# A change to a kernel

A Trainium2 kernel in raw Bass. Each change is traced through the code before it is run; then its result is given, and at the end why.

## The inputs

The reference program's inputs, by name, type and shape:

~~~text
x: float32 [8, 256, 256]
ctx_2048: float32 [8, 64, 256]
mask_BxS2_bk0: bool [8, 64]
L0_attn_A_factors: float32 [5, 2, 2]
L0_attn_W_b_rank: float32 [256, 64]
L0_attn_W_b_state: float32 [64, 32]
L0_attn_W_c_rank: float32 [32, 64]
L0_attn_W_c_model: float32 [64, 256]
L0_attn_D_vec: float32 [256]
L0_ffn_gate_w: float32 [1024, 256]
L0_ffn_gate_b: float32 [1024]
L0_ffn_val_w: float32 [1024, 256]
L0_ffn_val_b: float32 [1024]
L0_ffn_out_w: float32 [256, 1024]
L0_ffn_out_b: float32 [256]
L1_attn_W_in: float32 [256, 768]
L1_attn_b_in: float32 [768]
L1_attn_W_out: float32 [256, 256]
L1_attn_b_out: float32 [256]
L1_xattn_wq: float32 [256, 2048]
L1_xattn_wk: float32 [256, 512]
L1_xattn_wv: float32 [256, 512]
L1_xattn_wo: float32 [2048, 256]
L1_xattn_wk_ctx: float32 [256, 512]
L1_xattn_wv_ctx: float32 [256, 512]
L1_xattn_q_norm_w: float32 [128]
L1_xattn_k_norm_w: float32 [128]
L1_ffn_weight: float32 [256, 256]
L1_ffn_scale: float32 [256]
L1_ffn_expert_masks: float32 [32, 256, 256]
L1_ffn_router_w: float32 [32, 256]
~~~

## The kernel

This version passes the check below. Parts that the changes do not touch are left out, as marked.

~~~python
import numpy as np
import concourse.bass as bass
from concourse import mybir
from contextlib import ExitStack
B, S, D = 8, 256, 256
P = 128
J, C = S // P, D // P
T = 64
R, NS = 64, 32
LV = 5
HID = 1024
HC = HID // P
NH, DH = 16, 16
XH, XG, XD = 16, 4, 128
# ... lines 15 to 18 left out
STARTS = ((0, 128, 256, 448), (0, 256, 512, 832))
# ... lines 20 to 31 left out
MIX, CROSS, FFN, SELF, HYBRID, MOE = range(6)
def decoder_kernel(nc, I, out, rows, results):
    F32, BF, U8, U32 = mybir.dt.float32, mybir.dt.bfloat16, mybir.dt.uint8, mybir.dt.uint32
    ALU, ACT, AX = mybir.AluOpType, mybir.ActivationFunctionType, mybir.AxisListType
    ds = bass.ds
    with ExitStack() as ctx:
# ... lines 38 to 41 left out
        X = sb("X", [P, B, J, D])
        ident = sb("ident", [P, P])
# ... lines 44 to 63 left out
        gam = sb("gam", [P, 3])
# ... lines 65 to 67 left out
        bqk = sb("bqk", [P, 4])
        b_v = sb("b_v", [P, D])
        b_o = sb("b_o", [P, D])
        hmask = sb("hmask", [P, P // DH])
        causal = sb("causal", [P, J, S])
# ... lines 73 to 101 left out
        unmagic = sb("unmagic", [P, 1])
        eCT = sb("eCT", [P, C, T])
        arena = sb("arena", [P, 8448])
        small = sb("small", [P, 512])
        def cut(at, shape, dt=F32, src=arena):
# ... lines 107 to 118 left out
        PS = ctx.enter_context(nc.psum_tensor("PS", [P, 8, 512], F32))
        def bank(n, k=1):
            return PS[:, n:n + k, :].rearrange("p b n -> p (b n)")
# ... lines 122 to 130 left out
        s_x = sem("s_x")
# ... lines 132 to 134 left out
        s_xt = sem("s_xt")
# ... lines 136 to 147 left out
        c_ap, c_q, c_r, c_rs, c_xb = (sem(n) for n in ("c_ap", "c_q", "c_r", "c_rs", "c_xb"))
        c_g, c_v, c_si, c_h, c_s = (sem(n) for n in ("c_g", "c_v", "c_si", "c_h", "c_s"))
        c_hr, c_t, c_ht, c_o, c_y = (sem(n) for n in ("c_hr", "c_t", "c_ht", "c_o", "c_y"))
# ... lines 151 to 188 left out
        def over_parities(eng, body):
            body(0, 0, 2)
            body(1, 1, 2)
            with eng.Fori(0, B // 2 - 2) as n:
                body(2 * n + 2, 0, 2)
                body(2 * n + 3, 1, 2)
            body(B - 2, 0, 1)
            body(B - 1, 1, 0)
# ... lines 197 to 201 left out
        def after(eng, s, value):
            if type(value) is not int or value > 0:
                eng.wait_ge(s, value)
# ... lines 205 to 209 left out
        ternaries = cut(0, (3 * C * HID,), BF, early)
        wstage = EW[:, :, :].rearrange("p e n -> p (e n)").bitcast(F32)[:, 0:3 * C * HID]
        spare = EW[:, :, :].rearrange("p e n -> p (e n)").bitcast(F32)
        mring = cut(0, (4, C * D), F32, spare); ering = cut(2048, (4, C * D), BF, spare)
        experts_dram = results.rearrange("(e p) d -> e p d", p=P).bitcast(BF)
        bSC = cut(5120, (J, T)); bP = cut(5248, (J, T)); bPT = cut(5376, (S,))
        junk = cut(0, (C * HID // B,))
# ... lines 217 to 223 stand in the diff
        c_cur = small[:, 460:468].rearrange("p (a k) -> p a k", a=2)
        g_row = small[:, 468:500]; g_any = small[:, 500:501]; g_low = small[:, 501:502]; g_last = small[:, 502:503]
        g_half = small[:, 504:506]; g_both = small[:, 506:508]; g_unit = small[:, 508:509]
        dQ = cut(0, (2, 2, S)); dK = cut(1024, (2, 2, 2, S)); dP = cut(3072, (2, 4, 3 * P))
        dV = cut(6400, (2, J, NH, 2 * DH)); dY = cut(6912, (J, D), F32, spare)
        dPT = cut(0, (2, 4, 3 * P), F32, early); dOT = cut(3072, (C, S), F32, early); dR = cut(3584, (S,), F32, early)
        d_ones = cut(7424, (2, 2 * DH), F32, spare); d_mask = cut(7488, (P,), BF, spare)
        d_neg = small[:, 32:48].rearrange("p (a j r) -> p a j r", a=2, j=2)
        d_half = small[:, 48:50]; d_bq = small[:, 50:52]
# ... lines 233 to 237 left out
        eXT = cut(5632, (2, C, T + S), F32, spare)
# ... lines 239 to 243 left out
        eOT = cut(0, (XH, S), F32, early)
        e_ks = small[:, 112:124].rearrange("p (a b) -> p a b", a=3)
        e_kp = small[:, 124:136].rearrange("p (a b) -> p a b", a=3)
        e_rks = small[:, 136:148].rearrange("p (a b) -> p a b", a=3)
        e_q2 = small[:, 148:156].rearrange("p (a b) -> p a b", a=2)
        e_q3 = small[:, 440:448].rearrange("p (a b) -> p a b", a=2)
        e_rqs = small[:, 432:440].rearrange("p (a b) -> p a b", a=2)
        e_max = small[:, 164:168]
        e_neg = small[:, 168:176].rearrange("p (a b) -> p a b", a=2)
        e_sum = small[:, 176:184].rearrange("p (a b) -> p a b", a=2)
        e_inv = small[:, 184:188]
# ... lines 255 to 258 left out
        before = cut(7424, (P,), BF); onesb = cut(7488, (P,), BF)
# ... lines 260 to 265 left out
        f_m8 = small[:, 192:208].rearrange("p (a b) -> p a b", a=2)
        f_i8 = small[:, 208:224].bitcast(U32).rearrange("p (a b) -> p a b", a=2)
        f_if_ = small[:, 224:226]; f_neg = small[:, 226:228]
        f_sm = small[:, 232:248]; f_w = small[:, 248:264]
        f_slot = small[:, 264:280]; f_slotu = small[:, 280:296].bitcast(U32)
        f_tiles = small[0:NE, 296:297]; f_incl = small[0:NE, 297:298]
        f_ex = small[0:1, 304:304 + TILES]; f_exu = small[0:1, 368:368 + TILES].bitcast(U32)
        mark = {}
        @block.vector
        def _(dve):
            count = [0]
            def const(ins, name=None):
                count[0] += 1
                ins.then_inc(s_c, 1)
                dve.wait_ge(s_c, count[0])
                if name:
                    mark[name] = count[0]
            def ln_stats(phase, b):
# ... lines 284 to 288 left out
                if phase == FFN:
                    after(dve, c_ap, b)
                for j in range(J):
                    last = dve.bn_stats(st[:, j, :], tokens(b, j))
# ... lines 293 to 297 left out
            def tokens(b, j):
                return X[:, ds(b, 1), j, :].rearrange("p a d -> p (a d)")
            def batch(b):
                return X[:, ds(b, 1), :, :].rearrange("p a j d -> p (a j) d")
            def ln_apply(phase, b):
# ... lines 303 to 305 left out
                for j in range(J):
                    last = dve.tensor_scalar(XN[:, j, :], tokens(b, j), mv[:, j, 0:1], rstd[:, j:j + 1],
                                             ALU.subtract, ALU.mult)
                last.then_inc(s_xn, 1)
            def prepare(b, par):
                dve.wait_ge(c_ap, b + 1)
                dve.tensor_reduce(c_gx, XN[:, :, :], AX.X, ALU.max, apply_absolute_value=True).then_inc(c_q, 1)
                dve.wait_ge(c_q, 3 * b + 1)
                dve.tensor_scalar(c_gx, c_gx, 1e-5, 1.0 / 127, ALU.max, ALU.mult).then_inc(c_q, 1)
                dve.wait_ge(c_q, 3 * b + 2)
                dve.wait_ge(s_xn, FFN * B + b)
                dve.wait_ge(c_r, b + 1)
                for k in range(2):
                    dve.tensor_scalar(c_cur[:, par, 2 * k:2 * k + 2], c_gx, gam[:, k:k + 1], None, ALU.mult)
                dve.reciprocal(c_sx, c_gx).then_inc(c_q, 1)
            def bias_rows():
# ... lines 322 to 325 left out
                dve.tensor_reduce(g_any, g_row[:, 0:9], AX.X, ALU.add)
                dve.tensor_reduce(g_low, g_row[:, 3:9], AX.X, ALU.add, negate=True)
                dve.tensor_reduce(g_last, g_row[:, 6:9], AX.X, ALU.add, negate=True)
                const(dve.tensor_reduce(g_unit, g_both, AX.X, ALU.add))
                const(dve.tensor_scalar(biasF, biasF, g_unit, None, ALU.mult))
                const(dve.tensor_copy(biasV, biasF))
                const(dve.scalar_tensor_tensor(biasF, biasV, g_low, biasF, ALU.mult, ALU.add))
                const(dve.tensor_copy(biasV, biasF))
                const(dve.scalar_tensor_tensor(biasF, biasV, g_last, biasF, ALU.mult, ALU.add))
                const(dve.tensor_scalar(biasB, biasF, g_any, None, ALU.mult), "bias")
            def ternary(dst, src, scale):
                const(dve.tensor_scalar(src, src, scale, MAGIC, ALU.mult, ALU.add))
# ... lines 338 to 340 left out
            const(dve.tensor_copy(identb[:, :], ident[:, :]), "identb")
            for lv in range(LV):
                v = [fly[:, k, :].rearrange("r (a i c) -> r a i c", i=2, c=2 ** (LV - 1 - lv))
                     for k in (lv % 2, (lv + 1) % 2)]
                for o in range(2):
                    f = 4 * lv + o
                    const(dve.tensor_scalar(v[1][:, :, o, :], v[0][:, :, 0, :], factors[:, f:f + 1], None, ALU.mult))
                    const(dve.scalar_tensor_tensor(v[1][:, :, o, :], v[0][:, :, 1, :], factors[:, f + 2:f + 3],
                                                   v[1][:, :, o, :], ALU.mult, ALU.add), "fly")
# ... lines 350 to 355 left out
            for c in range(C):
                const(dve.tensor_copy(mix[:, c, :], PS[:, 3 + c, 0:D]))
                const(dve.scalar_tensor_tensor(mix[:, c, c * P:(c + 1) * P], ident[:, :], dvec[:, c:c + 1],
                                               PS[:, 3 + c, c * P:(c + 1) * P], ALU.mult, ALU.add), "mix")
# ... lines 360 to 362 left out
            const(dve.tensor_reduce(valid[:, :], mask[:, :, :], AX.X, ALU.max))
            def mixer(b, nxt):
# ... lines 365 to 367 left out
                dve.tensor_tensor(batch(b), batch(b), bank(1).rearrange("p (j d) -> p j d", j=J), ALU.add)\
# ... lines 369 to 371 left out
            const(dve.tensor_reduce(wsum[:, :], wpart[:, :, :], AX.X, ALU.add), "wsum")
            dve.wait_ge(s_ps, 1)
            const(dve.tensor_scalar(gam[:, :], PS[:, 7, 0:3], 1.0 / (D * HID), 1e-5, ALU.mult, ALU.max))
            const(dve.reciprocal(rgam[:, :], gam[:, :]))
            def clip(b, k):
# ... lines 377 to 380 left out
                dve.tensor_scalar(w, w, -1.0, MAGIC, ALU.max, ALU.add).then_inc(s_clip, 1)
            def read_out(b):
                dve.wait_ge(b_o2, b + 1)
                dve.tensor_tensor(batch(b), batch(b), bank(3).rearrange("p (j d) -> p j d", j=J), ALU.add)\
                    .then_inc(s_x, 1)
            def cross(b):
                last = type(b) is int and b == B - 1
# ... lines 388 to 390 left out
                dve.scalar_tensor_tensor(bSC, PS[:, 1, 0:J * T].rearrange("p (j t) -> p j t", j=J),
                                         1.0 / 16, bc(mbias[:, ds(b, 1), :], [P, J, T]),
                                         ALU.mult, ALU.add).then_inc(b_c, 1)
                dve.wait_ge(b_c, b + 1)
                dve.tensor_reduce(b_nm, bSC, AX.X, ALU.max, negate=True).then_inc(b_m, 1)
                if type(b) is not int or b > 0:
                    read_out(b - 1)
                if not last:
                    ln_stats(*((FFN, 0) if type(b) is int and b == B - 2 else (CROSS, b + 2)))
# ... lines 400 to 417 left out
            ln_stats(FFN, 1)
            read_out(B - 1)
            def widen(b, j, par):
                u = J * b + j
                dve.wait_ge(c_si, u + 1)
                dve.wait_ge(c_v, u + 1)
# ... lines 424 to 467 stand in the diff
                    for m in range(2):
                        last = dve.tensor_scalar(dK[:, par, e, m, :], PS[:, 7, m * S:(m + 1) * S],
                                                 bqk[:, 2 + m:3 + m], d_half[:, e:e + 1], ALU.add, ALU.mult)
                last.then_inc(d_k, 1)
            def self_values(b, par):
                dve.wait_ge(d_pl, b + 1)
                src = bank(7).rearrange("p (j h e d) -> p j h e d", j=J, e=2, d=DH)
                dst = dV[:, par].rearrange("p j (h e) (f d) -> p j h e f d", e=2, f=2)
                bias = b_v[:, :].rearrange("p (h e d) -> p h e d", e=2, d=DH)
                for e in range(2):
                    last = dve.tensor_tensor(dst[:, :, :, e, e, :], src[:, :, :, e, :],
                                             bc(bias[:, :, e, :].unsqueeze(1), [P, J, NH // 2, DH]), ALU.add)
                last.then_inc(d_vv, 1)
            def self_normalise(b, m):
                dve.wait_ge(d_pv, 4 * b + 2 * m + 2)
                after(dve, d_o, 2 * b + m)
                dve.reciprocal(dR, PS[:, 6, S:2 * S]).then_inc(d_r, 1)
                dve.wait_ge(d_r, 2 * b + m + 1)
                after(dve, d_y, b)
                dve.tensor_tensor(dOT[:, m, :], PS[:, 6, 0:S], dR, ALU.mult).then_inc(d_o, 1)
            def self_finish(b):
                dve.wait_ge(d_y, b + 1)
                dve.wait_ge(s_x, SELF * B + b)
                dve.tensor_tensor(dY, bank(7).rearrange("p (j d) -> p j d", j=J),
                                  bc(b_o[:, :].unsqueeze(1), [P, J, D]), ALU.add).then_inc(d_yb, 1)
                dve.wait_ge(d_yb, b + 1)
                dve.tensor_tensor(batch(b), batch(b), dY, ALU.add).then_inc(s_x, 1)
# ... lines 495 to 499 left out
            def square_key(b, k):
                n = P if k else T
                dve.wait_ge(e_sq, 3 * b + k + 1)
                dve.tensor_reduce(e_ks[0:n, k, :], eKF[0:n, k, :].rearrange("p (g d) -> p g d", g=XG),
                                  AX.X, ALU.add).then_inc(e_ssq, 1)
            def turn_key(b, k):
# ... lines 506 to 512 left out
                else:
# ... lines 514 to 522 left out
                    dve.tensor_tensor(eKF[:, k, :], eKF[:, k, :], eKB[:, k - 1, :], ALU.add).then_inc(e_ka, 1)
# ... lines 524 to 534 left out
            def self_attention(b, par, nxt):
                former = type(b) is not int or b > 0
                more = nxt[0] == SELF
                for i in range(4):
# ... lines 539 to 543 left out
                    for j, (at, n) in enumerate(((0, P), (P, 2 * P))):
                        last = dve.tensor_reduce(d_neg[:, i % 2, j, :], PS[:, 0:4, at:at + n], AX.X, ALU.max,
# ... lines 546 to 558 left out
                        self_finish(b - 1)
                    if i >= 1 or former:
                        self_turned(u - 1, (i - 1) % 4)
                    if i == 3 and not former:
                        tables()
                    if i == 3 and not more:
                        for k in range(3):
# ... lines 566 to 574 stand in the diff
            self_turned(4 * B - 1, 3)
            self_normalise(B - 1, 1)
            self_finish(B - 1)
            def rotate_query(v, i):
                j = i // XG
                dve.wait_ge(e_qs, v + 1)
                after(dve, e_qt, v - 1)
# ... lines 582 to 590 left out
            def finish_query(v, i):
                dve.wait_ge(e_qa, v + 1)
                dve.tensor_tensor(eQA[:, i % 2, :], eQA[:, i % 2, :], eQB[:, i % 2, :], ALU.add).then_inc(e_qb, 1)
# ... lines 594 to 600 left out
            def masked_max(v, i, tiles):
# ... lines 602 to 604 left out
                for t in tiles:
# ... lines 606 to 608 left out
                    dve.tensor_tensor_reduce(probs(i, t), PS[:, 3 + t % 2, 0:n], kmask[:, end - n:end],
                                             1.0, LOWEST, ALU.add, ALU.max, e_max[:, t:t + 1]).then_inc(e_mx, 1)
# ... lines 611 to 629 left out
            def hybrid_finish(b, j):
                dve.wait_ge(e_y, J * b + j + 1)
                dve.tensor_tensor(tokens(b, j), tokens(b, j), PS[:, 2, 0:D], ALU.add)\
                    .then_inc(s_x if j else e_yf, 1)
            def hybrid(b, par, nxt):
                former = type(b) is not int or b > 0
# ... lines 636 to 764 left out
        def _(sp):
            sp.dma_start(X[:, :, :, :], I["x"].rearrange("b (j p) d -> p b j d", p=P)).then_inc(s_lx, 16)
# ... lines 767 to 787 left out
            sp.dma_start(bqk[:, :], I["bqk"]).then_inc(s_l3, 16)
            sp.dma_start(b_v[:, :], I["b_v"].partition_broadcast(P)).then_inc(s_l3, 16)
            sp.dma_start(b_o[:, :], I["b_o"].partition_broadcast(P)).then_inc(s_l3, 16)
            sp.dma_start(hmask[:, :], I["hmask"]).then_inc(s_l3, 16)
            sp.dma_start(causal[:, :, :], I["causal"]).then_inc(s_l3, 16)
# ... lines 793 to 830 left out
            with sp.Fori(0, B) as b:
                sp.wait_ge(s_x, MOE * B + b + 1)
                sp.dma_start(out[ds(b, 1)].rearrange("a (j p) d -> p (a j) d", p=P),
                             X[:, ds(b, 1), :, :].rearrange("p a j d -> p (a j) d")).then_inc(s_out, 16)
            sp.wait_ge(s_out, 16 * B)
        @block.gpsimd
        def _(pool):
# ... lines 838 to 840 left out
            pool.memset(unmagic[:, :], -MAGIC).then_inc(s_pc, 1)
# ... lines 842 to 844 left out
            def rstds(phase, b):
                n = phase * B + b
                held(pool, s_mv, n + 1)
                pool.tensor_scalar(ve[:, :], mv[:, :, 1], LN_EPS, None, ALU.add).then_inc(s_ve, 1)
# ... lines 849 to 853 left out
            def offsets(b):
                pool.tensor_scalar(c_neg, mv[:, :, 0], -1.0, None, ALU.mult).then_inc(c_rs, 1)
                pool.wait_ge(c_rs, 6 * b + 1)
                pool.wait_ge(s_rs, FFN * B + b + 1)
                pool.tensor_tensor(c_off, c_neg, rstd[:, :], ALU.mult).then_inc(c_rs, 1)
            def scale_rows(b):
                held(pool, c_q, 3 * b + 3)
                pool.tensor_copy(c_rb[:, :, 0], c_sx).then_inc(c_rs, 1)
                pool.wait_ge(c_rs, 6 * b + 3)
                pool.tensor_tensor(c_r1, c_sx, c_rb[:, :, 0], ALU.subtract).then_inc(c_rs, 1)
# ... lines 864 to 874 left out
            def out_bias(b):
                pool.wait_ge(c_ap, b + 1)
                pool.tensor_tensor(X[:, ds(b, 1), :, :].rearrange("p a j d -> p (a j) d"),
                                   X[:, ds(b, 1), :, :].rearrange("p a j d -> p (a j) d"),
                                   bc(ffo_b[:, :].unsqueeze(1), [P, J, D]), ALU.add).then_inc(c_xb, 1)
            def ffn(b, par, left):
# ... lines 881 to 889 left out
            pool.memset(cR, 0.0).then_inc(c_r, 1)
# ... lines 891 to 922 left out
            def key_scales(b, k):
                n = P if k else T
                held(pool, e_ssq, 3 * b + k + 1)
                pool.tensor_scalar(e_kp[0:n, k, :], e_ks[0:n, k, :], RMS_EPS * XD, None, ALU.add).then_inc(e_ve, 1)
                pool.wait_ge(e_ve, 3 * b + k + 1)
                pool.tensor_tensor(e_rks[0:n, k, :], e_kp[0:n, k, :], halves[0:n, 0:XG], ALU.pow).then_inc(e_rk, 1)
            def query_scales(v, i):
                after(pool, e_qf, v - 1)
                held(pool, e_qs, v + 1)
                pool.tensor_scalar(e_q3[:, i % 2, :], e_q2[:, i % 2, :], RMS_EPS * XD, None, ALU.add).then_inc(e_qv, 1)
# ... lines 933 to 981 left out
        def _(act):
            def turned_copy(b, par, at):
                act.wait_ge(s_xtp, HYBRID * B + b + 1)
                src = bank(at).rearrange("p (c s) -> p c s", c=C)
                act.activation(eXT[:, par, :, T:T + S], src, ACT.Copy)
                act.activation(eXT[:, par, :, 0:T], src[:, :, S - T:S], ACT.Copy).then_inc(s_xt, 1)
            def xt_copy(nxt, used=(), at=0):
# ... lines 989 to 992 left out
                act.activation(XT[:, :, :].rearrange("p c s -> p (c s)"), bank(at), ACT.Copy).then_inc(s_xt, 1)
# ... lines 994 to 1003 left out
            def applied(b):
                act.wait_ge(s_rs, FFN * B + b + 1)
                act.wait_ge(c_rs, 6 * b + 2)
                act.wait_ge(s_xtp, FFN * B)
                act.wait_ge(s_xn, FFN * B + b)
                for j in range(J):
                    last = act.activation(XN[:, j, :], X[:, ds(b, 1), j, :].rearrange("p a d -> p (a d)"), ACT.Identity,
                                          bias=c_off[:, j:j + 1], scale=rstd[:, j:j + 1])
                last.then_inc(c_ap, 1)
            def rounded(b):
                act.wait_ge(c_q, 3 * b + 3)
                after(act, s_xtp, FFN * B + b)
                act.wait_ge(c_ap, b + 1)
                for j in range(J):
                    last = act.activation(cXQ[:, j, :], XN[:, j, :], ACT.Identity, bias=magic[:, 0:1],
                                          scale=c_sx[:, j:j + 1])
                last.then_inc(s_xn, 1)
# ... lines 1021 to 1028 stand in the diff
                    at = ds(C * HID * k + C * HID // B * b, C * HID // B)
                    act.wait_ge(s_clip, 2 * n + 2)
                    act.activation(ternaries[:, at], wstage[:, at], ACT.Identity, bias=unmagic[:, 0:1])\
                        .then_inc(s_tern, 1)
                if nxt[0] != CROSS:
                    applied(0)
                act.wait_ge(b_m, b + 1)
                act.wait_ge(b_t, b)
                for j in range(J):
                    last = act.activation(bP[:, j, :], bSC[:, j, :], ACT.Exp, bias=b_nm[:, j:j + 1],
# ... lines 1039 to 1046 left out
                act.activation(bPT[0:T, :], PS[0:T, 2, 0:S], ACT.Copy).then_inc(b_tc, 1)
# ... lines 1048 to 1050 left out
            def evict(b, j):
                u = J * b + j
                act.wait_ge(c_t, u + 1)
                after(act, c_o, u)
                act.activation(cHT.rearrange("p a b -> p (a b)"), bank(5, 2), ACT.Identity, bias=unmagic[:, 0:1])\
                    .then_inc(c_ht, 1)
            def gated(b, j, par):
                u = J * b + j
                act.wait_ge(c_g, u + 1)
                act.wait_ge(c_q, 3 * b + 3)
                after(act, c_h, u)
                act.activation(cHS, bank(1, 2), ACT.Silu, scale=c_cur[:, par, j:j + 1]).then_inc(c_si, 1)
            def quantised(b, j):
                u = J * b + j
                act.wait_ge(c_s, 3 * u + 3)
                after(act, c_t, u)
# ... lines 1067 to 1087 stand in the diff
            applied(1)
            gated(0, 0, 0)
            over_parities(act, ffn)
            evict(B - 1, 1)
            act.wait_ge(s_l3, 16 * 7)
            def self_queries(b, par):
                act.wait_ge(d_pq, b + 1)
                for m in range(2):
                    last = act.activation(dQ[:, par, m, :], PS[:, 7, m * S:(m + 1) * S], ACT.Identity,
                                          bias=d_bq[:, m:m + 1], scale=0.25)
                last.then_inc(d_q, 1)
            def self_turned(u, i):
                for r in (0, 1):
                    act.wait_ge(d_t, 4 * u + r + 1)
                    after(act, d_pv, u - 1)
                    act.activation(dPT[:, i % 2, r, :], PS[:, 4 + r, 0:3 * P], ACT.Copy).then_inc(d_pt, 1)
            def raw_keys(b, k, at=2):
# ... lines 1105 to 1107 left out
                act.activation(eKR[0:n, k, :], PS[0:n, at, :], ACT.Copy).then_inc(e_kr, 1)
            def turned_keys(b, par, k, at=2):
# ... lines 1110 to 1112 left out
                act.activation(eKT[:, par, :, start:start + n],
                               PS[:, at, 0:XG * n].rearrange("p (g n) -> p g n", g=XG), ACT.Copy).then_inc(e_kc, 1)
            def context(b):
                after(act, e_v, 3 * b)
                act.activation(eCT[:, :, :], ctxT[:, :, ds(b, 1), :].rearrange("p c a t -> p c (a t)"), ACT.Copy)\
                    .then_inc(e_ct, 1)
            def self_attention(b, par, nxt):
                former = type(b) is not int or b > 0
                more = nxt[0] == SELF
                for i in range(4):
# ... lines 1123 to 1134 left out
                    for r in range(4):
                        act.activation(dP[:, i % 2, r, 0:P], PS[:, r, 0:P], ACT.Exp, bias=d_neg[:, i % 2, 0, r:r + 1])
                        act.activation(dP[:, i % 2, r, P:3 * P], PS[:, r, P:3 * P], ACT.Exp,
                                       bias=d_neg[:, i % 2, 1, r:r + 1]).then_inc(d_e, 1)
# ... lines 1139 to 1156 left out
            def turned_query(v):
                act.wait_ge(e_qt, v + 1)
                after(act, e_s, GH * v)
                act.activation(eQT.rearrange("p (t h q) -> p h t q", t=4, h=GH),
                               PS[:, 2, :].rearrange("p (h t q) -> p h t q", t=4, h=GH), ACT.Copy).then_inc(e_qc, 1)
            def exps(v, i):
# ... lines 1163 to 1165 left out
                for t in range(GH):
                    tile = eP[:, i % 4, STARTS[j][t]:STARTS[j][t] + WIDTHS[j][t]]
                    last = act.activation(tile, tile, ACT.Exp, bias=e_neg[:, i % 2, t:t + 1],
                                          accum_out=e_sum[:, i % 2, t:t + 1])
                last.then_inc(e_e, 1)
            def turned_probs(v):
                act.wait_ge(e_t, v + 1)
                after(act, e_pv, v)
                act.activation(ePT[:, 0:512], PS[:, 5, :], ACT.Copy).then_inc(e_pta, 1)
            def outputs(b, i):
# ... lines 1176 to 1179 left out
                act.activation(eOT[:, GH * g:GH * g + GH, j * P:(j + 1) * P].rearrange("p h (t q) -> p h t q", t=4),
                               PS[:, 0, :].rearrange("p (t h q) -> p h t q", t=4, h=GH), ACT.Copy).then_inc(e_oc, 1)
            def values(b, par, k):
                act.wait_ge(e_v, 3 * b + k + 1)
                if k == 0:
                    act.activation(eVC[par][0:T, :], PS[0:T, 2, :], ACT.Copy)
                    act.activation(eVA[par][T:P, :], PS[T:P, 2, :], ACT.Copy).then_inc(e_vr, 1)
                elif k == 1:
                    act.activation(eVB[par], PS[:, 2, :], ACT.Copy).then_inc(e_vr, 1)
                else:
                    act.activation(eVA[par][0:T, :], PS[0:T, 2, :], ACT.Copy).then_inc(e_vr, 1)
            def hybrid(b, par, nxt):
                former = type(b) is not int or b > 0
                more = nxt[0] == HYBRID
                for i in range(8):
# ... lines 1195 to 1219 left out
                    elif former:
# ... lines 1221 to 1242 left out
            def keep(b):
                act.wait_ge(s_xn, MOE * B + b + 1)
                act.activation(fROW[:, ds(J * b, J), :], XN[:, :, :], ACT.Copy).then_inc(f_row, 1)
            def route(b, nxt):
# ... lines 1247 to 1250 left out
                for j in range(J):
                    last = act.activation(fE[:, j, :], fLG[:, j, :], ACT.Exp, bias=f_neg[:, j:j + 1],
# ... lines 1253 to 1261 left out
            def parts(n):
                for k in range(RING):
# ... lines 1264 to 1266 left out
                    act.activation(sXH[:, k].rearrange("p t n -> p (t n)"), bank(k), ACT.Copy).then_inc(f_xh, 1)
                    act.wait_ge(f_r1, u + 1)
                    act.activation(sXM[:, k].rearrange("p t n -> p (t n)"), sR[:, k, :], ACT.Copy).then_inc(f_xm, 1)
                    if k >= 3:
                        store(k - 3, u - 3)
                    elif type(n) is not int or n > 0:
# ... lines 1273 to 1277 left out
        def _(pe):
            def product(dst, lhs, rhs, first=True, last=True):
                return pe.matmul(dst, lhs, rhs, start=first, stop=last)
            def xt_turn(phase, b, to=0):
                n = phase * B + b
                pe.wait_ge(s_xn, n + 1)
                pe.wait_ge(s_xt, n)
                for c in range(C):
                    for j in range(J):
                        at = c * S + j * P
                        last = pe.transpose(PS[:, to, at:at + P], XN[:, j, c * P:(c + 1) * P], ident[:, :])
                last.then_inc(s_xtp, 1)
            def level_turn(b):
# ... lines 1291 to 1303 stand in the diff
            product(PS[0:NS, 2, 0:D], wcrT[:, :], wcm[:, :]).then_inc(s_pp, 1)
            pe.wait_ge(s_c, mark["folds"])
            for c in range(C):
                last = product(PS[:, 3 + c, 0:D], b_fold[:, c * P:(c + 1) * P], c_fold[:, :])
            last.then_inc(s_pp, 1)
            xt_turn(MIX, 0)
            pe.wait_ge(s_c, mark["mix"])
            def mixer(b, nxt):
                pe.wait_ge(s_xt, b + 1)
# ... lines 1313 to 1322 left out
            def cross_scores(b):
                pe.wait_ge(s_xt, CROSS * B + b + 1)
# ... lines 1325 to 1330 left out
            def cross(b, nxt):
# ... lines 1332 to 1335 left out
                for j in range(J):
                    last = pe.transpose(PS[0:T, 2, j * P:(j + 1) * P], bP[:, j, :], ident[:, :])
# ... lines 1338 to 1349 left out
            def project(b, part, done):
                pe.wait_ge(s_xt, SELF * B + b + 1)
                for m in range(2):
                    for c in range(C):
                        last = product(PS[:, 7, m * S:(m + 1) * S], w_in[:, c, (2 * part + m) * P:(2 * part + m + 1) * P],
                                       XT[:, c, :], c == 0, c == C - 1)
                last.then_inc(done, 1)
            def project_values(b):
                pe.wait_ge(s_xt, SELF * B + b + 1)
# ... lines 1359 to 1363 left out
            def widen(first, weights, group, j):
                for n in range(2):
                    for c in range(C):
                        product(PS[:, first + n, :], cXT[:, c, j * P:(j + 1) * P], weights[:, c, 512 * n:512 * n + 512],
                                c == 0, False)
                for n in range(2):
                    rows = slice(32 * (group + n), 32 * (group + n) + 32)
                    last = product(PS[:, first + n, :], cRT[rows, j * P:(j + 1) * P], biasB[rows, :], False, True)
                return last
            def gate(b, j):
                u = J * b + j
                pe.wait_ge(s_xt, FFN * B + b + 1)
                after(pe, c_si, u)
                widen(1, gateT, 0, j).then_inc(c_g, 1)
            def value(b, j):
# ... lines 1379 to 1398 stand in the diff
                last.then_inc(c_o, 1)
            def ffn(b, par, left):
                for j in range(J):
                    if j == 0:
# ... lines 1403 to 1419 stand in the diff
            pe.wait_ge(s_x, FFN * B)
            value(0, 0)
            over_parities(pe, ffn)
            xt_turn(SELF, 0)
# ... lines 1424 to 1429 stand in the diff
            def project_out(b):
                pe.wait_ge(d_o, 2 * b + 2)
                for j in range(J):
                    for c in range(C):
                        last = product(PS[:, 7, j * D:(j + 1) * D], dOT[:, c, j * P:(j + 1) * P], w_out[:, c, :],
                                       c == 0, c == C - 1)
                last.then_inc(d_y, 1)
            def keys(b, par, k, at=2):
                n = P if k else T
                if k:
                    pe.wait_ge(s_xt, HYBRID * B + b + 1)
                else:
                    pe.wait_ge(e_ct, b + 1)
                for c in range(C):
                    last = product(PS[0:n, at, :], eXT[:, par, c, T + (k - 1) * P:T + k * P] if k else eCT[:, c, :],
                                   (wk if k else wkc)[:, c, :], c == 0, c == C - 1)
                last.then_inc(e_k, 1)
            def turn_keys(b, k, at=2):
                n = P if k else T
                held(pe, e_kf, 3 * b + k + 1)
                for g in range(XG):
                    last = pe.transpose(PS[:, at, g * n:(g + 1) * n], eKF[0:n, k, g * XD:(g + 1) * XD], ident[0:n, 0:n])
                last.then_inc(e_kt, 1)
            def self_scores(b, i, par):
# ... lines 1454 to 1458 left out
                for at, n, j in ((0, P, 0), (P, 2 * P, 1)):
                    for r in range(4):
                        rows = slice(2 * DH * r, 2 * DH * (r + 1))
                        product(PS[:, r, at:at + n], dQ[rows, par, m, j * P:(j + 1) * P], dK[rows, par, e, m, 0:n],
                                j == 0, False)
                for r in range(4):
                    last = product(PS[:, r, :].rearrange("p (j n) -> p j n", j=2)[:, :, 0:P], identb[:, :],
                                   bc(d_mask.unsqueeze(1), [P, 2, P]), False, True)
                last.then_inc(d_s, 1)
            def self_turn(u, i, r):
# ... lines 1469 to 1473 left out
                for k in range(3):
                    last = pe.transpose(PS[:, 4 + r % 2, k * P:(k + 1) * P], dP[:, i % 2, r, k * P:(k + 1) * P], ident[:, :])
                last.then_inc(d_t, 1)
            def self_outputs(b, i, par):
# ... lines 1478 to 1484 left out
                for summed in range(2):
                    for k in range(2):
                        for r in range(4):
                            weights = d_ones[:, e, :] if summed else dV[:, par, k, 8 * m + 2 * r + e, :]
                            last = product(PS[2 * DH * r:2 * DH * (r + 1), 6, summed * S + k * P:(summed + 1) * S], weights,
                                           dPT[:, i % 2, r, 2 * P * k:2 * P + P * k], e + k + summed == 0, e + k + summed == 3)
                last.then_inc(d_pv, 1)
            def self_attention(b, par, nxt):
                former = type(b) is not int or b > 0
                more = nxt[0] == SELF
                for i in range(4):
# ... lines 1496 to 1523 left out
                    if i == 1 and not more:
                        pe.wait_ge(s_xt, HYBRID * B + 1)
# ... lines 1526 to 1573 left out
            def turn_probs(v, i):
                j = i // XG
                pe.wait_ge(e_p, v + 1)
                for t in range(GH):
                    at = STARTS[j][t]
# ... lines 1579 to 1583 left out
            def outputs(v, i, par):
                j, g = i // XG, i % XG
                at = slice(g * XD, (g + 1) * XD)
# ... lines 1587 to 1590 left out
                if j == 0:
                    product(PS[:, 0, 256:512], eVB[par][0:T, at], ePT[0:T, 768:1024], False, True).then_inc(e_pv, 1)
                    return
                product(PS[:, 0, :], eVB[par][:, at], ePT[:, 512:1024], False, False)
                product(PS[:, 0, 256:512], eVC[par][0:T, at], ePT[0:T, 1024:1280], False, True).then_inc(e_pv, 1)
            def hybrid(b, par, nxt):
                former = type(b) is not int or b > 0
                more = nxt[0] == HYBRID
                for i in range(8):
# ... lines 1600 to 1641 left out
                    if further[2]:
# ... lines 1643 to 1650 left out
                        if i == 2 and not more:
                            pe.wait_ge(s_xt, MOE * B + 1)
# ... lines 1653 to 1682 left out
            def route(b, nxt):
                pe.wait_ge(s_xt, MOE * B + b + 1)
# ... lines 1685 to 1776 left out
        "causal": tiled(tri), "kmask": tiled(kmask),
# ... lines 1778 to 1789 left out
~~~

## The check

Each version is built for the chip and then run in the instruction-level simulator with its race detector on. The run must end, and the outputs must be finite and agree with the reference within bounds. A version can fail by a data race, a semaphore race, a deadlock, NaN or inf, wrong values, a read of memory that it has not written, or a refusal by the build. The simulator fills memory that was never written with NaN and refuses most reads of bytes that still belong to an earlier tile.

## Change 1, to the kernel above

~~~diff
--- before.py
+++ after.py
@@ -217,7 +217,7 @@
         b_nm = small[:, 0:2]; b_sum = small[:, 2:4]; b_ri = small[:, 4:6]; b_rv = small[:, 6:8]
         cXQ = cut(0, (J, D)); cR = cut(512, (J, P)); cXT = cut(768, (C, S), BF); cRT = cut(1024, (S,), BF)
         cHS = cut(1152, (HID,)); cH = cut(2176, (2, HID)); cHR = cut(4224, (HID,)); cHT = cut(5248, (HC, P), BF)
-        c_gx = small[:, 8:10]; c_sx = small[:, 12:14]; c_hm = small[:, 22:23]; c_sh = small[:, 24:26]; c_so = small[:, 26:28]
+        c_gx = small[:, 8:10]; c_sx = small[:, 12:14]; c_hm = small[:, 22:23]; c_sh = small[:, 24:26]; c_so = small[:, 26:30].rearrange("p (a j) -> p a j", a=2)
         c_neg = small[:, 448:450]; c_off = small[:, 450:452]
         c_rb = small[:, 452:456].bitcast(BF)[:, 0:6].rearrange("p (j i) -> p j i", j=J)
         c_r1 = small[:, 456:458]; c_r2 = small[:, 458:460]
@@ -424,44 +424,46 @@
                 after(dve, c_hr, u - 1)
                 dve.scalar_tensor_tensor(cH[:, j, :], bank(3, 2), c_cur[:, par, 2 + j:3 + j], cHS, ALU.mult, ALU.mult)\
                     .then_inc(c_h, 1)
-            def step_size(b, j):
+            def step_size(b, j, par):
                 u = J * b + j
                 dve.wait_ge(c_h, u + 1)
                 dve.tensor_reduce(c_hm, cH[:, j, :], AX.X, ALU.max, apply_absolute_value=True).then_inc(c_s, 1)
                 dve.wait_ge(c_s, 3 * u + 1)
                 dve.tensor_scalar(c_hm, c_hm, 1e-5, 1.0 / 127, ALU.max, ALU.mult).then_inc(c_s, 1)
                 dve.wait_ge(c_s, 3 * u + 2)
-                dve.tensor_scalar(c_so[:, j:j + 1], c_hm, gam[:, 2:3], None, ALU.mult)
+                dve.tensor_scalar(c_so[:, par, j:j + 1], c_hm, gam[:, 2:3], None, ALU.mult)
                 dve.reciprocal(c_sh[:, j:j + 1], c_hm).then_inc(c_s, 1)
-            def narrow(b, j, at=7):
+            def narrow(b, j, par, at=7):
                 u = J * b + j
                 dve.wait_ge(c_o, u + 1)
                 dve.wait_ge(c_xb, b + 1)
-                dve.scalar_tensor_tensor(tokens(b, j), PS[:, at, 0:D], c_so[:, j:j + 1], tokens(b, j), ALU.mult, ALU.add)\
+                dve.scalar_tensor_tensor(tokens(b, j), PS[:, at, 0:D], c_so[:, par, j:j + 1], tokens(b, j), ALU.mult, ALU.add)\
                     .then_inc(s_x if j else c_y, 1)
             def ffn(b, par, left):
                 for j in range(J):
                     widen(b, j, par)
-                    step_size(b, j)
+                    step_size(b, j, par)
                     if j == 0 and left == 2:
                         ln_stats(FFN, b + 2)
                     if j == 0 and left == 0:
                         ln_stats(SELF, 0)
-                    if j == 1:
-                        narrow(b, 0)
-                    elif type(b) is not int or b > 0:
-                        narrow(b - 1, 1)
+                    if type(b) is not int or b > 0:
+                        narrow(b - 1, j, 1 - par)
                     if j == 1 and left == 2:
                         prepare(b + 2, par)
                     if j == 1 and left == 0:
                         ln_apply(SELF, 0)
             prepare(1, 1)
-            over_parities(dve, ffn)
-            narrow(B - 1, J - 1, 1)
             dve.wait_ge(s_l5, 64)
             ternary(ew[:, :, :], ew[:, :, :], 2.0)
             mark["ew"] = count[0]
             dve.wait_ge(s_l3, 16 * 7)
+            const(dve.tensor_reduce(d_half, hmask[:, :].rearrange("p (a e) -> p e a", e=2), AX.X, ALU.add))
+            const(dve.tensor_scalar(d_bq, bqk[:, 0:2], 0.25, None, ALU.mult))
+            const(dve.tensor_copy(d_mask, causal[:, 0, 0:P]), "self")
+            over_parities(dve, ffn)
+            narrow(B - 1, 0, 1)
+            narrow(B - 1, 1, 1, 1)
             def self_keys(b, par):
                 dve.wait_ge(d_pk, b + 1)
                 for e in range(2):
@@ -566,9 +568,6 @@
                             square_key(0, k)
                         for k in range(3):
                             turn_key(0, k)
-            const(dve.tensor_reduce(d_half, hmask[:, :].rearrange("p (a e) -> p e a", e=2), AX.X, ALU.add))
-            const(dve.tensor_scalar(d_bq, bqk[:, 0:2], 0.25, None, ALU.mult))
-            const(dve.tensor_copy(d_mask, causal[:, 0, 0:P]), "self")
             self_keys(0, 0)
             over_pairs(dve, SELF, self_attention)
             self_normalise(B - 1, 0)
@@ -1021,8 +1020,8 @@
             def levels(b):
                 act.wait_ge(s_xtp, FFN * B + b + 1)
                 after(act, c_v, 2 * b)
-                act.activation(cXT.rearrange("p c s -> p (c s)"), bank(5), ACT.Identity, bias=unmagic[:, 0:1])
-                act.activation(cRT, PS[:, 6, 0:S], ACT.Copy).then_inc(s_xt, 1)
+                act.activation(cXT.rearrange("p c s -> p (c s)"), bank(0), ACT.Identity, bias=unmagic[:, 0:1])
+                act.activation(cRT, PS[:, 7, D:D + S], ACT.Copy).then_inc(s_xt, 1)
             def cross(b, nxt):
                 def ready(k):
                     n = 3 * b + k
@@ -1067,21 +1066,21 @@
                 act.activation(cHR, cH[:, j, :], ACT.Identity, bias=magic[:, 0:1], scale=c_sh[:, j:j + 1]).then_inc(c_hr, 1)
             def ffn(b, par, left):
                 for j in range(J):
-                    if j == 1:
-                        evict(b, 0)
-                    elif type(b) is not int or b > 0:
-                        evict(b - 1, 1)
                     if j == 0 and left > 0:
                         rounded(b + 1)
                     if j == 0:
                         gated(b, 1, par)
                     elif left > 0:
                         gated(b + 1, 0, 1 - par)
-                    if j == 0 and left > 0:
-                        levels(b + 1)
                     if j == 1 and left == 2:
                         applied(b + 2)
                     quantised(b, j)
+                    if j == 1:
+                        evict(b, 0)
+                    elif type(b) is not int or b > 0:
+                        evict(b - 1, 1)
+                    if j == 0 and left > 0:
+                        levels(b + 1)
                     if j == 1 and left == 0:
                         xt_copy((SELF, 0))
             levels(0)
@@ -1291,13 +1290,13 @@
                 pe.wait_ge(s_xn, FFN * B + b + 1)
                 pe.wait_ge(c_r, b + 2)
                 pe.wait_ge(s_xt, FFN * B + b)
-                after(pe, c_ht, 2 * b - 2)
-                for j in range(J):
-                    pe.transpose(PS[:, 6, j * P:(j + 1) * P], cR[:, j, :], ident[:, :])
+                after(pe, c_y, b - 1)
+                for j in range(J):
+                    pe.transpose(PS[:, 7, D + j * P:D + (j + 1) * P], cR[:, j, :], ident[:, :])
                 for c in range(C):
                     for j in range(J):
                         at = c * S + j * P
-                        last = pe.transpose(PS[:, 5, at:at + P], cXQ[:, j, c * P:(c + 1) * P], ident[:, :])
+                        last = pe.transpose(PS[:, 0, at:at + P], cXQ[:, j, c * P:(c + 1) * P], ident[:, :])
                 last.then_inc(s_xtp, 1)
             pe.wait_ge(s_c, mark["fly"])
             product(PS[0:NS, 1, 0:D], fly[:, LV % 2, :], wbrT[:, :])
@@ -1379,20 +1378,20 @@
                 u = J * b + j
                 after(pe, c_h, u)
                 widen(3, valT, 2, j).then_inc(c_v, 1)
-            def turn(b, j, mixed):
+            def turn(b, j):
                 u = J * b + j
                 after(pe, c_ht, u)
-                if mixed:
-                    pe.wait_ge(s_xt, FFN * B + b + 2)
                 pe.wait_ge(c_hr, u + 1)
                 for m in range(HC):
                     last = pe.transpose(PS[:, 5 + m // 4, m % 4 * P:m % 4 * P + P], cHR[:, m * P:(m + 1) * P], ident[:, :])
                 last.then_inc(c_t, 1)
-            def down(b, j, at=7):
+            def down(b, j, at=7, mixed=False):
                 pe.wait_ge(c_ht, J * b + j + 1)
-                if j == 1:
+                if mixed:
+                    pe.wait_ge(s_xt, FFN * B + b + 3)
+                if at == 7 and j == 1:
                     pe.wait_ge(c_y, b + 1)
-                elif type(b) is not int or b > 0:
+                elif at == 7 and (type(b) is not int or b > 0):
                     pe.wait_ge(s_x, FFN * B + b)
                 for m in range(HC):
                     last = product(PS[:, at, 0:D], cHT[:, m, :], outT[:, m, :], m == 0, m == HC - 1)
@@ -1403,17 +1402,17 @@
                         gate(b, 1)
                     elif left > 0:
                         gate(b + 1, 0)
-                    if j == 1:
-                        down(b, 0)
-                    elif type(b) is not int or b > 0:
-                        down(b - 1, 1)
                     if j == 0:
                         value(b, 1)
                     elif left > 0:
                         value(b + 1, 0)
                     if j == 0 and left > 0:
                         level_turn(b + 1)
-                    turn(b, j, j == 0 and left > 0)
+                    turn(b, j)
+                    if j == 1:
+                        down(b, 0)
+                    elif type(b) is not int or b > 0:
+                        down(b - 1, 1, 7, left > 0)
             pe.wait_ge(s_tern, 3 * B)
             pe.wait_ge(s_c, mark["bias"])
             gate(0, 0)
@@ -1424,6 +1423,7 @@
             pe.wait_ge(c_si, J * B)
             down(B - 1, 1, 1)
             pe.wait_ge(s_l3, 16 * 7)
+            pe.wait_ge(c_y, B)
             project(0, 0, d_pq)
             pe.wait_ge(d_q, 1)
             project(0, 1, d_pk)
~~~

### Trace

1. Hunks in diff order.
- `c_so` grows from `small[:, 26:28]` to `small[:, 26:30]`, indexed by parity and j.
- DVE: `step_size` and `narrow` take `par`. `ffn` now issues `narrow(b - 1, j, 1 - par)`. The `ew` ternary and the three "self" constants move before `over_parities`. Two narrows follow it.
- The "self" constants leave their old place before `self_keys(0, 0)`.
- ACT: `levels` reads bank 0 and bank 7 columns 256:512. `evict` and `levels` move after `quantised`.
- PE: `level_turn` writes bank 0 and bank 7 columns 256:512, and its `c_ht` wait becomes `c_y`.
- PE: `turn` loses its `s_xt` wait. `down` gains `mixed` and is issued after `turn`. `pe.wait_ge(c_y, B)` precedes `project(0, 0, d_pq)`.

2. Space and shape of `c_so`. Printed neighbours in `small` are 22:23, 24:26 and 32:48, so 28:30 overlaps no printed view; some names are left out. The view is [P,2,2], and `c_so[:, par, j:j + 1]` is a [P,1] scalar in SBUF, which is legal.

3. Are `c_so` values live at the right time? Body 0 writes row 0. Body 1 writes row 1 at j=0, and then `narrow(0, 0, 0)` reads row 0. Body 2 (par 0) rewrites row 0 column 0 only after body 1 has issued both narrows of batch 0. Batch 7 has par 1, and both final narrows pass par 1. For the write-to-read hazard, the Trainium skill warns that DVE's drain does not make a same-engine read safe. Here `narrow` waits on `c_o`, which follows `down`, `evict`, `turn` and `quantised`, and `quantised` waits `c_s` at 3u+3. That increment is on the reciprocal behind the `c_so` write, so the value has landed.

4. `c_sh` and `cH` still have one slot per j. `widen(b+1, j)` waits `after(dve, c_hr, u - 1)`. With u = 2b+2+j this is `c_hr` ≥ 2b+1+j, so `quantised(b, j)` has finished reading both.

5. Middle trip, j=0, is there a cycle?
- PE: `gate(b,1)` needs `c_si` 2b+1. `value(b,1)` needs `c_h` 2b+1. `level_turn(b+1)` needs `s_xn` FFN·B+b+2, `c_r` b+3, `s_xt` FFN·B+b+1 and `c_y` b.
- `c_y` = b comes from `narrow(b-1,0)`, which follows `widen(b,0)` and `step_size(b,0)` and needs `c_o` 2b−1. `down(b-1,0)` gave that in the former body.
- ACT: `rounded(b+1)`, `gated(b,1)`, `quantised(b,0)` (`c_t` ≥ 2b, from `turn(b-1,1)`), then `evict(b-1,1)` (`c_t` 2b, `c_o` 2b−1), then `levels(b+1)` (`c_v` 2b+2).
- PE `turn(b,0)` needs `c_ht` 2b and `c_hr` 2b+1. Then `down(b-1,1)` needs `c_ht` 2b, `s_xt` FFN·B+b+2 and `c_y` b.
Each source comes before its waiter, and no printed wait points forward.

6. Middle trip, j=1.
- PE `gate(b+1,0)` needs `s_xt` FFN·B+b+2 and `c_si` 2b+2. `value(b+1,0)` needs `c_h` 2b+2, whose `widen(b,1)` needs `c_hr` 2b.
- ACT `quantised(b,1)` needs `c_t` 2b+1, and `evict(b,0)` needs `c_o` 2b, both from PE's j=0 part. `turn(b,1)` then has its `c_ht` 2b+1 and `c_hr` 2b+2.
- `down(b,0)` needs `s_x` FFN·B+b from `narrow(b-1,1)`, whose `c_o` is 2b.
- `prepare(b+2)` still waits `c_ap` b+3, and ACT's `applied(b+2)` needs nothing later on DVE. This trip drains.

7. Can bank 7 be touched by two engines at once? The skill asks for guarding by bank and quadrant, so disjoint columns do not help. `level_turn(b+1)` writes after `c_y` ≥ b, so `narrow(b-1,0)` has finished; `narrow(b-2,1)` is earlier still. `levels(b+1)` reads, and `down(b-1,1)` writes only after `s_xt` reaches FFN·B+(b−1)+3, exactly the increment of `levels(b+1)`. `narrow(b-1,1)` follows that down.
At b=0 no `down` runs at j=0, so is `down(0,0)` unguarded against `levels(1)`? `gate(1,0)` is ahead of it on PE and waits `s_xt` ≥ FFN·B+2, which closes the gap. In body B−1 there is no level turn, and `left > 0` is false.

8. `has_written` in bank 7. A first matmul clears bits for the whole bank. No accumulation group is open there when the transposes run, and `down` starts its own group after `levels` has read. The data is unharmed.

9. Bank 0. `level_turn(b+1)` waits `s_xt` FFN·B+b+1, so `levels(b)` has read it. `level_turn(0)` waits `s_xt` FFN·B, so all CROSS copies are out. `xt_turn(SELF, 0)` waits `s_xt` SELF·B, the last `levels`. For bank 7 at `level_turn(0)`, printed CROSS code uses banks 1, 2 and 3, and `gam` was read from bank 7 before it. Parts of CROSS are left out.

10. Banks 5 and 6 now serve only `turn` within FFN. `turn(u)` waits `c_ht` ≥ u, so `evict(u-1)` has read them. The lost `s_xt` wait protected level data that no longer lives there.

11. `cXT` and `cRT`: `levels(b+1)` waits `c_v` 2b+2, so `value(b,1)` and the older `gate(b,1)` are complete; matmuls finish in program order. `cHT`: `evict(u)` waits `c_o` ≥ u.

12. The tail. ACT's `xt_copy` comes after `evict(B-1,0)`, so PE finishes `down(B-1,0)` and reaches `xt_turn(SELF,0)`. `evict(B-1,1)` then feeds `down(B-1,1,1)` in bank 1, guarded by `c_si` 2B. `project(0,0)` overwrites bank 7, and `narrow(B-1,0)` is now late; the new `c_y` ≥ B holds it back, with exactly B increments available.

13. The moved "self" constants: `mark["self"]` used to come after the last narrow, so its wait could have protected bank 1. Does anything else? `self_scores` consumes `dK`, and `self_keys(0, 0)` sits after `narrow(B-1,1,1,1)` in the DVE queue, with `d_k` on its last instruction. The consumer's wait is left out, but it reads `dK` and cannot do without one. `d_mask` is words 7488:7552 of `spare`; `wstage` ends at 6144, `mring`/`ering` at 3072 and `eXT` at 6912, so FFN traffic misses it. `d_half` and `d_bq` at 48:52 miss the FFN scalars, and their inputs are covered by `s_l3` 112.

14. DVE now waits `s_l5` and `s_l3` before FFN. If a load behind them waited on FFN progress there would be a hang. The SP lines around those loads are left out. `bqk`, `hmask` and `causal` are separate tensors and need no reuse wait; `ew` cannot be checked.

15. No printed fault remains. The riskiest new access is bank 7 shared by level rows and `down`; it is closed by `pe.wait_ge(s_xt, FFN * B + b + 3)` and, for batch 0, by the `s_xt` wait in `gate(1,0)`. Residual risk lies in the unseen load waits. The forecast is a pass.

Verdict before the run: it passes the check (chance of passing: 80 in 100).

### Result

The version passed the check. It also gave the right result on a Trainium2 chip.

## Why change 1 passed

A near version failed with a data race:

~~~text
RaceCondition: Single-core race (core 0)
READ(small) without proper synchronization with prior op WRITE(small) which is DVE instruction #303, but this READ is only synchronized with DVE instructions through #302.
Prior Instruction I-561 : DVE TensorScalarPtr wait:S[c_s]>=11 out=[dt.float32@small_set+27:[[512, 128], [1, 1]]] in=[dt.float32@small_set+22:[[512, 128], [1, 1]], dt.float32@gam_set+2:[[3, 128], [1, 1]]] op0=AluOpType.mult reverse0=False op1=AluOpType.bypass reverse1=False apply_transpose=False is_tensor_scalar_addr=False is_scalar_tensor_tensor=False is_tensor_tensor_scan=False negate_second_output=False 
[cut]
~~~

From that version to this one (the hunks that bear on the fault; 3 others are left out):

~~~diff
--- before.py
+++ after.py
@@ -218,5 +218,5 @@
         cXQ = cut(0, (J, D)); cR = cut(512, (J, P)); cXT = cut(768, (C, S), BF); cRT = cut(1024, (S,), BF)
         cHS = cut(1152, (HID,)); cH = cut(2176, (2, HID)); cHR = cut(4224, (HID,)); cHT = cut(5248, (HC, P), BF)
-        c_gx = small[:, 8:10]; c_sx = small[:, 12:14]; c_hm = small[:, 22:23]; c_sh = small[:, 24:26]; c_so = small[:, 26:28]
+        c_gx = small[:, 8:10]; c_sx = small[:, 12:14]; c_hm = small[:, 22:23]; c_sh = small[:, 24:26]; c_so = small[:, 26:30].rearrange("p (a j) -> p a j", a=2)
         c_neg = small[:, 448:450]; c_off = small[:, 450:452]
         c_rb = small[:, 452:456].bitcast(BF)[:, 0:6].rearrange("p (j i) -> p j i", j=J)
@@ -425,5 +425,5 @@
                 dve.scalar_tensor_tensor(cH[:, j, :], bank(3, 2), c_cur[:, par, 2 + j:3 + j], cHS, ALU.mult, ALU.mult)\
                     .then_inc(c_h, 1)
-            def step_size(b, j):
+            def step_size(b, j, par):
                 u = J * b + j
                 dve.wait_ge(c_h, u + 1)
@@ -432,16 +432,16 @@
                 dve.tensor_scalar(c_hm, c_hm, 1e-5, 1.0 / 127, ALU.max, ALU.mult).then_inc(c_s, 1)
                 dve.wait_ge(c_s, 3 * u + 2)
-                dve.tensor_scalar(c_so[:, j:j + 1], c_hm, gam[:, 2:3], None, ALU.mult)
+                dve.tensor_scalar(c_so[:, par, j:j + 1], c_hm, gam[:, 2:3], None, ALU.mult)
                 dve.reciprocal(c_sh[:, j:j + 1], c_hm).then_inc(c_s, 1)
-            def narrow(b, j, at=7):
+            def narrow(b, j, par, at=7):
                 u = J * b + j
                 dve.wait_ge(c_o, u + 1)
                 dve.wait_ge(c_xb, b + 1)
-                dve.scalar_tensor_tensor(tokens(b, j), PS[:, at, 0:D], c_so[:, j:j + 1], tokens(b, j), ALU.mult, ALU.add)\
+                dve.scalar_tensor_tensor(tokens(b, j), PS[:, at, 0:D], c_so[:, par, j:j + 1], tokens(b, j), ALU.mult, ALU.add)\
                     .then_inc(s_x if j else c_y, 1)
             def ffn(b, par, left):
                 for j in range(J):
                     widen(b, j, par)
-                    step_size(b, j)
+                    step_size(b, j, par)
                     if j == 0 and left == 2:
                         ln_stats(FFN, b + 2)
@@ -449,5 +449,5 @@
                         ln_stats(SELF, 0)
                     if type(b) is not int or b > 0:
-                        narrow(b - 1, j)
+                        narrow(b - 1, j, 1 - par)
                     if j == 1 and left == 2:
                         prepare(b + 2, par)
@@ -463,6 +463,6 @@
             const(dve.tensor_copy(d_mask, causal[:, 0, 0:P]), "self")
             over_parities(dve, ffn)
-            narrow(B - 1, 0)
-            narrow(B - 1, 1, 1)
+            narrow(B - 1, 0, 1)
+            narrow(B - 1, 1, 1, 1)
             def self_keys(b, par):
                 dve.wait_ge(d_pk, b + 1)
~~~

The riskiest point is the delayed narrow. `narrow(b - 1, j, 1 - par)` is now issued after `step_size(b, j, par)`, so a step size must outlive its successor's computation. What keeps it right is the two-row `c_so`: `step_size` writes `c_so[:, par, j:j + 1]` and the late narrow reads row `1 - par`.

The near version had one column per j. Its message names a DVE write to `small` +27 behind `c_s` >= 11. That is 3u+2 with u=3, so `step_size(1, 1)` writing `c_so[:, 1:2]`. The reader is not named; it is likely `narrow(0, 1)`, next in the queue, whose `c_o` >= 2 covers only the older write. Even when ordered, it would scale batch 0 by batch 1's step (not run). The deciding rule, from the message, is that a read needs synchronization with the last DVE write of those bytes. The Trainium skill's page on VectorE agrees: the drain does not make a same-engine read safe.

An unconditional `s_xt` wait in `down(b - 1, 1)` would hang (not run; the near version's PE lines are not printed). `down(B-2, 1)` would need FFN·B+B+1, one above the last `levels`; that increment comes from `xt_copy`, whose transpose is later on PE. `left > 0` removes that wait. `pe.wait_ge(c_y, B)` guards bank 7 against `project(0, 0, d_pq)`.

The trace in hindsight. The forecast was right. Step 3 decided it: it put the two parities in separate rows and ordered the old value through `c_o`, `quantised` and `c_s` at 3u+3. Steps 7 and 12 closed bank 7; FFN·B+b+2 for `levels(b+1)` and the B increments of `c_y` recount correctly.



Step 13 guessed that the left-out `self_scores` wait covers `dK`. Steps 2, 9 and 14 rested partly on left-out names, CROSS lines and load lines. The result settles, for the checker's run, the hang feared from the earlier `s_l5` and `s_l3` waits and shows no clash at `small` 28:30 or in banks 0 and 7. The chip gave the right result too.

To carry over. When a pipeline change moves a consumer behind the next trip's producer, give every small per-trip scalar it reads its own slot per trip in flight, and check that its wait covers the last write to that slot. Also check that a newly added wait's count can still be reached in the last trip.
